# Two graph layers with Laplacian eigenvectors and routed expert feed-forward

A Trainium2 kernel in raw Bass, and a series of changes to it. Each change is traced through the code, then its result is given.

Each engine runs its own instruction stream, and counting semaphores order the streams. The first part builds a 64 by 64 Laplacian, makes it tridiagonal in 62 Householder passes shared by the vector, tensor and scalar engines through `hh_dve`, `hh_pe` and `hh_act`, and goes on to its eigenvalues and eigenvectors. Later stages loop over 16 tiles of 512 tokens: a graph layer, a router, experts, a second graph layer with batch norm, a second router and its experts. In `stage_route` the vector engine computes the gates in 25 steps counted by `dv`, the tensor engine makes the logits and turns the gates into `ps[1]`, and the sync engine stores `gT` to DRAM. In the tile loops a local `after` turns the tile index and a count per tile into the semaphore value to wait for.

## The inputs

The reference program's inputs, by name, type and shape:

~~~text
x: float32 [128, 64, 128]
adj: float32 [64, 64]
L0_gnn_W1: float32 [128, 128]
L0_gnn_b1: float32 [128]
L0_gnn_W2: float32 [128, 128]
L0_gnn_b2: float32 [128]
L0_ffn_router_w: float32 [8, 128]
L0_ffn_w1: float32 [8, 341, 128]
L0_ffn_w2: float32 [8, 128, 341]
L0_ffn_w3: float32 [8, 341, 128]
L1_gnn_W1: float32 [256, 128]
L1_gnn_b1: float32 [256]
L1_gnn_g1: float32 [256]
L1_gnn_be1: float32 [256]
L1_gnn_W2: float32 [128, 256]
L1_gnn_b2: float32 [128]
L1_gnn_g2: float32 [128]
L1_gnn_be2: float32 [128]
L1_ffn_Wr: float32 [128, 8]
L1_ffn_W1s: float32 [128, 512]
L1_ffn_b1s: float32 [512]
L1_ffn_W2s: float32 [512, 128]
L1_ffn_b2s: float32 [128]
L1_ffn_W1p: float32 [8, 128, 512]
L1_ffn_b1p: float32 [8, 512]
L1_ffn_W2p: float32 [8, 512, 128]
L1_ffn_b2p: float32 [8, 128]
~~~

## The kernel

This version passes the check below. Parts that the changes do not touch are left out, as marked.

~~~python
import numpy as np
import concourse.bass as bass
from concourse import mybir
from contextlib import ExitStack
F32 = mybir.dt.float32
ALU = mybir.AluOpType
ACT = mybir.ActivationFunctionType
AX = mybir.AxisListType
N = 64
P = 128
D = 128
STEPS = N - 2
POINTS = 8
PASSES = 7
REFINE = 3
BIG = 1e15
C_ID = 0
C_ONE = C_ID + P
C_LOW = C_ONE + P
C_SEL = C_LOW + N
C_DUP = C_SEL + N
C_PT = C_DUP + P
C_DOWN = C_PT + POINTS
C_J = C_DOWN + N
C_EXP = C_J + 1
C_COLS = C_EXP + 32
def constants():
# ... lines 28 to 37 left out
    c[:, C_EXP:C_EXP + 32] = np.tile(8 - np.arange(8), 4)
    return c
class Count:
    def __init__(self, eng, sem):
        self.eng, self.sem, self.n = eng, sem, 0
    def inc(self, ins):
        self.n += 1
        ins.then_inc(self.sem, 1)
        return self.n
    def chain(self, ins):
        self.eng.wait_ge(self.sem, self.inc(ins))
        return self.n
def hold(eng, sem, value):
    eng.wait_ge(sem, value)
    eng.nop(nofuse=True)
def eig_memory(sb, pb):
    m = {}
    for name, shape in dict(
        A=[N, N], AT=[P, N], rowsum=[P, 4], dinv=[P, 4], dd=[P, N], L=[N, N], LT=[N, N],
        Ah=[P, N], tri=[N, N], QT=[N, N], Q=[N, N], X3=[N, 3], S2=[N, 3], c=[N, 8], v=[N, 1],
        rowv=[1, N], rowu=[1, N], H=[N, N], B=[N, N], AI=[N, 2 * N],
        TB=[P, N], EB=[P, N], NE2=[P, N], lim=[P, 8], xs=[P, POINTS],
        TX=[P, N * POINTS], PV=[P, N * POINTS], RC=[P, POINTS], neg=[P, N * POINTS], cnt=[P, POINTS],
        PVC=[P, N], DM=[N, N], g=[N, N], g2=[N, N], onehot=[N, N], rf=[N, N], rb=[N, N], zf=[N, N], zb=[N, N],
        Z=[N, N], ZT=[N, N], sq=[N, N], zc=[N, 8],
        X=[N, N], XT=[N, N], R=[N, N], AX=[N, N], LD=[N, N], den=[N, N], num=[N, N], E0=[N, N], mask=[N, N],
        W=[N, N], sg=[N, 8], sc=[N, 24], UT2=[N, P],
# ... lines 65 to 67 left out
def eig_vector(nc, dve, S, C, m, ps, k1, k2, UB, UTB, AHB):
    V = nc.vector
    own = Count(dve, S("eig_dve"))
    ch = own.chain
    ident = C[0:N, C_ID:C_ID + N]
    low = C[0:N, C_LOW:C_LOW + N]
    sel = C[0:N, C_SEL:C_SEL + N]
    A, AT = m["A"], m["AT"]
# ... lines 76 to 79 left out
    V.tensor_reduce(rs[0:N, 1:2], AT[0:N, :], AX.X, ALU.add).then_inc(own.sem, 1); own.n += 1
    ch(V.tensor_tensor(m["sq"][:, :], A[:, :], ident, ALU.mult))
    ch(V.tensor_reduce(rs[0:N, 2:3], m["sq"][:, :], AX.X, ALU.add))
    ch(V.tensor_tensor(rs[0:N, 3:4], rs[0:N, 0:1], rs[0:N, 1:2], ALU.add))
# ... lines 84 to 91 left out
    ch(V.tensor_tensor(m["c"][:, 4:5], m["c"][:, 4:5], dinv[0:N, 3:4], ALU.mult))
    ch(V.tensor_scalar(m["AI"][:, 0:N], ident, m["c"][:, 4:5], None, ALU.mult))
    V.tensor_scalar(m["AI"][:, N:2 * N], ident, m["c"][:, 5:6], None, ALU.mult).then_inc(S("dinv_diag"), 1)
    ch(V.tensor_scalar(m["L"][:, :], ident, dinv[0:N, 0:1], None, ALU.mult))
    ch(V.tensor_tensor(m["L"][:, :], m["L"][:, :], A[:, :], ALU.subtract))
    ch(V.tensor_scalar(m["L"][:, :], m["L"][:, :], m["c"][:, 4:5], None, ALU.mult))
    dve.wait_ge(S("dinv_rows"), 1)
    ch(V.tensor_tensor(m["L"][:, :], m["L"][:, :], ps[0][0:N, 0:N], ALU.mult))
    V.tensor_copy(m["dd"][:, 0:1], ps[0][:, P:P + 1]).then_inc(own.sem, 1); own.n += 1
    ch(V.tensor_tensor(m["Ah"][0:N, :], AT[0:N, :], ident, ALU.add))
    ch(V.tensor_tensor(m["Ah"][N:P, :], AT[N:P, :], C[N:P, C_ID + N:C_ID + P], ALU.add))
    ch(V.tensor_scalar(m["Ah"][:, :], m["Ah"][:, :], m["dd"][:, 0:1], None, ALU.mult))
# ... lines 104 to 106 left out
    for h in (0, N):
        ch(V.tensor_tensor(AHB[h:h + N, h:h + N], m["Ah"][h:h + N, :], ps[0][h:h + N, N:2 * N], ALU.mult))
    V.tensor_copy(m["QT"][:, :], ident).then_inc(own.sem, 1); own.n += 1
    V.nop() if False else None
    dve.wait_ge(S("eig_dve"), own.n)
    V.tensor_copy(m["H"][:, :], m["L"][:, :]).then_inc(S("lap_ready"), 1)
    dve.wait_ge(S("lap_turned"), 1)
    ch(V.tensor_tensor(m["L"][:, :], m["L"][:, :], ps[1][0:N, 0:N], ALU.add))
    V.tensor_scalar(m["L"][:, :], m["L"][:, :], 0.5, None, ALU.mult).then_inc(S("lap_sym"), 1)
    hd, hp, ha = S("hh_dve"), S("hh_pe"), S("hh_act")
    ND, NP, NA = 17, 6, 2
    psA, psN, psR, psH, psB = ps[0], ps[1], ps[2], ps[3], ps[4]
    X3, S2, c = m["X3"], m["S2"], m["c"]
    dve.wait_ge(S("hh_first"), 1)
    with dve.Fori(0, STEPS) as k:
        b = k * ND
        def step(n, ins, wait=True):
            ins.then_inc(hd, 1)
            if wait:
                hold(dve, hd, b + n)
        hold(dve, hp, k * NP)
        step(1, V.tensor_copy(X3[:, 1:2], sel[:, bass.ds(k, 1)]), False)
        step(2, V.tensor_tensor(X3[:, 2:3], psA[0:N, bass.ds(k, 1)], low[:, bass.ds(k + 1, 1)], ALU.mult), False)
        step(3, V.tensor_tensor(X3[:, 0:1], psA[0:N, bass.ds(k, 1)], low[:, bass.ds(k, 1)], ALU.mult), False)
        hold(dve, hp, k * NP + 1)
        step(4, V.tensor_copy(S2[:, :], psN[0:N, 0:3]), False)
        step(5, V.tensor_scalar(c[:, 0:1], psN[0:N, 1:2], 0.0, 2.0, ALU.is_ge, ALU.mult), False)
        step(6, V.tensor_scalar(c[:, 1:2], psN[0:N, 2:3], 0.0, None, ALU.is_gt))
        hold(dve, ha, k * NA + 1)
        step(7, V.scalar_tensor_tensor(out=c[:, 2:3], in0=c[:, 0:1], scalar=-1.0, in1=c[:, 7:8],
                                       op0=ALU.add, op1=ALU.mult))
        step(8, V.scalar_tensor_tensor(out=m["v"][:, :], in0=X3[:, 1:2], scalar=c[:, 2:3], in1=X3[:, 0:1],
                                       op0=ALU.mult, op1=ALU.add), False)
        step(9, V.scalar_tensor_tensor(out=c[:, 3:4], in0=S2[:, 1:2], scalar=c[:, 2:3], in1=S2[:, 0:1],
                                       op0=ALU.mult, op1=ALU.add))
        step(10, V.tensor_scalar(c[:, 3:4], c[:, 3:4], 1e-36, None, ALU.max))
        step(11, V.reciprocal(c[:, 4:5], c[:, 3:4]))
        step(12, V.tensor_tensor(c[:, 5:6], c[:, 4:5], c[:, 1:2], ALU.mult))
        hold(dve, hp, k * NP + 2)
        step(13, V.tensor_copy(m["rowv"][:, :], psR[0:1, 0:N]), False)
        step(14, V.tensor_scalar(m["rowu"][:, :], psR[0:1, 0:N], c[0:1, 5:6], None, ALU.mult), False)
        hold(dve, hp, k * NP + 3)
        step(15, V.tensor_tensor(m["H"][:, :], ident, psH[0:N, 0:N], ALU.subtract), False)
        hold(dve, hp, k * NP + 4)
        step(16, V.tensor_copy(m["B"][:, :], psB[0:N, 0:N]), False)
        hold(dve, hp, k * NP + 6)
        step(17, V.tensor_copy(m["QT"][:, :], ps[5][0:N, 0:N]), False)
    ch(V.tensor_tensor(m["AI"][:, 0:N], psA[0:N, 0:N], ident, ALU.mult))
    V.tensor_tensor(m["AI"][:, N:2 * N], psA[0:N, 0:N], sel, ALU.mult).then_inc(S("tri_parts"), 1)
    TB, EB, NE2, lim = m["TB"], m["EB"], m["NE2"], m["lim"]
    ch(V.memset(EB[:, :], 0.0))
    dve.wait_ge(S("tri_rows"), 1)
    ch(V.tensor_copy(TB[0:N, :], ps[1][0:N, 0:N]))
    ch(V.tensor_copy(TB[N:P, :], ps[1][N:P, 0:N][:, ::-1]))
    ch(V.tensor_copy(EB[0:N, 0:N - 1], ps[1][0:N, N:2 * N - 1]))
# ... lines 162 to 171 left out
    TX = m["TX"][:, :].rearrange("p (i q) -> p i q", i=N)
    PV = m["PV"][:, :].rearrange("p (i q) -> p i q", i=N)
    RC = m["RC"]
    def pivots(link, q):
        link(V.tensor_tensor(TX[:, :, 0:q], TB[:, :].unsqueeze(2).to_broadcast([P, N, q]),
                             m["xs"][:, 0:q].unsqueeze(1).to_broadcast([P, N, q]), ALU.subtract))
        link(V.tensor_copy(PV[:, 0, 0:q], TX[:, 0, 0:q]))
        for i in range(1, N):
            link(V.reciprocal(RC[:, 0:q], PV[:, i - 1, 0:q]))
            link(V.scalar_tensor_tensor(out=PV[:, i, 0:q], in0=RC[:, 0:q], scalar=NE2[:, i - 1:i],
                                        in1=TX[:, i, 0:q], op0=ALU.mult, op1=ALU.add))
    sect = S("sect_dve")
    PER = 2 + 2 * (N - 1) + 6
    with dve.Fori(0, PASSES) as p:
        at = [0]
        def link(ins):
            at[0] += 1
            ins.then_inc(sect, 1)
            hold(dve, sect, p * PER + at[0])
        link(V.tensor_scalar(m["xs"][:, :], C[:, C_PT:C_PT + POINTS], lim[:, 4:5], lim[:, 3:4], ALU.mult, ALU.add))
        pivots(link, POINTS)
# ... lines 193 to 209 left out
    DF, DM = m["PVC"][0:N, :], m["DM"]
# ... lines 211 to 229 left out
    Z = m["Z"]
# ... lines 231 to 245 left out
    for r in range(REFINE):
        dve.wait_ge(S("gram_ready"), r + 1)
        V.tensor_copy(m["AX"][:, :], ps[1][0:N, 0:N]).then_inc(S("ax_ready"), 1)
        ch(V.tensor_tensor(R[:, :], ident, ps[0][0:N, 0:N], ALU.subtract))
        ch(V.tensor_tensor(m["sq"][:, :], ident, ps[0][0:N, 0:N], ALU.mult))
        ch(V.tensor_reduce(zc[:, 5:6], m["sq"][:, :], AX.X, ALU.add))
        ch(V.reciprocal(zc[:, 5:6], zc[:, 5:6]))
        dve.wait_ge(S("s_ready"), r + 1)
        ch(V.tensor_tensor(m["sq"][:, :], ident, ps[2][0:N, 0:N], ALU.mult))
        ch(V.tensor_reduce(zc[:, 6:7], m["sq"][:, :], AX.X, ALU.add))
        ch(V.tensor_tensor(zc[:, 7:8], zc[:, 6:7], zc[:, 5:6], ALU.mult))
        V.tensor_scalar(m["LD"][:, :], ident, zc[:, 7:8], None, ALU.mult).then_inc(S("lamdiag_ready"), 1)
        dve.wait_ge(S("lamrow_ready"), r + 1)
        ch(V.tensor_scalar(m["den"][:, :], ps[3][0:N, 0:N], zc[:, 7:8], None, ALU.subtract))
# ... lines 260 to 272 left out
        ch(V.tensor_tensor(R[:, :], R[:, :], m["E0"][:, :], ALU.add))
        V.tensor_tensor(m["LD"][:, :], R[:, :], ident, ALU.add).then_inc(S("e_ready"), 1)
        dve.wait_ge(S("x_next"), r + 1)
        V.tensor_copy(m["XT"][:, :], ps[4][0:N, N:2 * N]).then_inc(own.sem, 1); own.n += 1
# ... lines 277 to 307 left out
def eig_tensor(nc, pe, S, C, m, ps):
    T = nc.tensor
    ident, ones = C[0:N, C_ID:C_ID + N], C[0:N, C_ONE:C_ONE + P]
    def mm(out, lhsT, rhs):
        return T.matmul(out, lhsT, rhs, start=True, stop=True)
    pe.wait_ge(S("const_in"), 16)
    pe.wait_ge(S("dinv_diag"), 1)
    pe.wait_ge(S("eig_dve"), 1)
    mm(ps[0][:, 0:P], ones, m["AI"][:, :])
    mm(ps[0][:, P:P + 1], C[0:N, C_DUP:C_DUP + P], m["c"][:, 5:6]).then_inc(S("dinv_rows"), 1)
    pe.wait_ge(S("lap_ready"), 1)
    T.transpose(ps[1][0:N, 0:N], m["H"][:, :], ident).then_inc(S("lap_turned"), 1)
    pe.wait_ge(S("lap_sym"), 1)
    T.transpose(ps[0][0:N, 0:N], m["L"][:, :], ident).then_inc(S("hh_first"), 1)
    hd, hp, ha = S("hh_dve"), S("hh_pe"), S("hh_act")
    ND, NP, NA = 17, 6, 2
    with pe.Fori(0, STEPS) as k:
        b = k * ND
        hold(pe, hd, b + 3)
        mm(ps[1][0:N, 0:3], m["X3"][:, 0:1].to_broadcast([N, N]), m["X3"][:, 0:3]).then_inc(hp, 1)
        hold(pe, hd, b + 8)
        mm(ps[2][0:1, 0:N], m["v"][:, :], ident).then_inc(hp, 1)
        hold(pe, hd, b + 14)
        mm(ps[3][0:N, 0:N], m["rowv"][:, :], m["rowu"][:, :]).then_inc(hp, 1)
        hold(pe, hd, b + 15)
        hold(pe, ha, k * NA + 2)
        mm(ps[4][0:N, 0:N], m["tri"][:, :], m["H"][:, :]).then_inc(hp, 1)
        hold(pe, hd, b + 16)
        mm(ps[0][0:N, 0:N], m["H"][:, :], m["B"][:, :]).then_inc(hp, 1)
        mm(ps[5][0:N, 0:N], m["H"][:, :], m["QT"][:, :]).then_inc(hp, 1)
    pe.wait_ge(S("tri_parts"), 1)
    mm(ps[1][:, 0:P], ones, m["AI"][:, :]).then_inc(S("tri_rows"), 1)
# ... lines 340 to 343 left out
    pe.wait_ge(S("z_ready"), 1)
    T.transpose(ps[4][0:N, 0:N], m["Z"][:, :], ident).then_inc(S("z_turned"), 1)
    T.transpose(ps[6][0:N, 0:N], m["QT"][:, :], ident)
    pe.wait_ge(S("zt_ready"), 1)
    mm(ps[6][0:N, N:2 * N], m["ZT"][:, :], m["QT"][:, :])
# ... lines 349 to 361 left out
    mm(ps[0][0:N, 0:N], m["X"][:, :], m["Q"][:, :]).then_inc(S("w_ready"), 1)
    pe.wait_ge(S("ut_ready"), 1)
    mm(ps[1][:, 0:N], m["UT2"][:, :], ident)
    mm(ps[1][:, N:2 * N], C[0:N, C_DUP:C_DUP + P], m["UT2"][:, 0:N]).then_inc(S("blocks_ready"), 1)
def eig_scalar(nc, act, S, m, ps):
    act.wait_ge(S("deg_ready"), 1)
    act.wait_ge(S("eig_dve"), 1)
    nc.scalar.activation(m["c"][:, 2:4], m["c"][:, 0:2], ACT.Sqrt).then_inc(S("deg_root"), 1)
    hd, ha = S("hh_dve"), S("hh_act")
    act.wait_ge(S("hh_first"), 1)
    act.wait_ge(S("dinv_rows"), 1)
    with act.Fori(0, STEPS) as k:
        hold(act, hd, k * 17 + 4)
        nc.scalar.activation(m["c"][:, 7:8], m["S2"][:, 0:1], ACT.Sqrt).then_inc(ha, 1)
        nc.scalar.copy(m["tri"][:, :], ps[0][0:N, 0:N]).then_inc(ha, 1)
    act.wait_ge(S("znorm2"), 1)
    nc.scalar.activation(m["zc"][:, 3:4], m["zc"][:, 2:3], ACT.Sqrt).then_inc(S("znorm"), 1)
TILES = 16
PAIRS = 4
TOK = PAIRS * P
# ... lines 382 to 385 left out
EPS = 1e-5
def stage_gnn0(nc, eng, who, S, C, t, ps):
    X, XT = t["X"], t["xT"]
    ident = C[:, C_ID:C_ID + P]
    dv, pe_s, ac = S("g0_dve"), S("g0_pe"), S("g0_act")
    ND, NP, NA = 24, 4, 4
    with eng.Fori(0, TILES) as i:
        xt = X[:, bass.ds(i * PAIRS, PAIRS), :]
        def after(sem, per, n):
            hold(eng, sem, i * per + n)
        if who == "dve":
            V = nc.vector
            def layernorm(n):
                for q in range(PAIRS):
                    V.bn_stats(t["bn"][:, q, :], t["xw"][:, q, :]).then_inc(dv, 1)
                after(dv, ND, n + 4)
                for q in range(PAIRS):
                    V.bn_aggr(t["mv"][:, q, :], t["bn"][:, q, :]).then_inc(dv, 1)
                after(dv, ND, n + 8)
                V.tensor_scalar(t["sd"][:, 0:PAIRS], t["mv"][:, :, 1], EPS, None, ALU.add).then_inc(dv, 1)
# ... lines 406 to 414 left out
            ins.then_inc(dv, 1)
            after(pe_s, NP, 3)
            V.tensor_tensor(t["gm"][:, :], ps[2][:, :], t["b2row"][:, :], ALU.add).then_inc(dv, 1)
            after(pe_s, NP, 4)
            V.tensor_tensor(t["xw"][:, :, :], t["xw"][:, :, :], ps[3][:, :].rearrange("p (q d) -> p q d", q=PAIRS),
                            ALU.add).then_inc(dv, 1)
# ... lines 421 to 432 left out
        if who == "pe":
            T = nc.tensor
# ... lines 435 to 448 left out
            for q in range(PAIRS):
                ins = T.transpose(ps[4][:, q * P:(q + 1) * P], t["xh"][:, q, :], ident)
            ins.then_inc(S("g0_turned"), 1)
        if who == "act":
            A = nc.scalar
            after(dv, ND, 10)
            A.activation(t["sd"][:, 4:4 + PAIRS], t["sd"][:, 0:PAIRS], ACT.Sqrt).then_inc(ac, 1)
            after(pe_s, NP, 1)
            A.copy(t["ga"][:, :], ps[0][:, :]).then_inc(ac, 1)
            after(pe_s, NP, 2)
            A.activation(t["gh"][:, :], ps[1][:, :], ACT.Relu, bias=t["b1g0"][:, 0:1]).then_inc(ac, 1)
            after(dv, ND, 23)
            A.activation(t["sd"][:, 4:4 + PAIRS], t["sd"][:, 0:PAIRS], ACT.Sqrt).then_inc(ac, 1)
def stage_route(nc, eng, who, S, C, t, ps, layer):
    XT = t["xT"]
    ident = C[:, C_ID:C_ID + P]
    s = lambda n: S(f"r{layer}_{n}")
    dv = s("dve")
    ND = 25
    W = PAIRS * E8
    a, b, o1, o2, sc = (t["rt"][:, k, :] for k in range(5))
    v = lambda x: x.rearrange("p (q e) -> p q e", q=PAIRS)
    cols = lambda k: t["rc"][:, k, :]
    wide = lambda k: cols(k).unsqueeze(2).to_broadcast([P, PAIRS, E8])
    with eng.Fori(0, TILES) as i:
        def after(sem, per, n):
            hold(eng, sem, i * per + n)
        if who == "dve":
            V = nc.vector
            at = [0]
            def go(ins):
                at[0] += 1
                ins.then_inc(dv, 1)
                after(dv, ND, at[0])
            after(s("gates_turned"), 1, 0)
            go(V.tensor_copy(t["xr"][:, :], XT[:, bass.ds(i * TOK, TOK)]))
            after(s("logits"), 1, 1)
            go(V.tensor_copy(a, ps[0][:, 0:W]))
            go(V.tensor_reduce(cols(0), v(a), AX.X, ALU.max))
            go(V.tensor_tensor(v(a), v(a), wide(0), ALU.subtract))
            after(s("exp"), 1, 1)
            go(V.tensor_reduce(cols(1), v(b), AX.X, ALU.add))
            go(V.reciprocal(cols(2), cols(1)))
            go(V.tensor_tensor(v(b), v(b), wide(2), ALU.mult))
# ... lines 493 to 502 left out
            go(V.tensor_tensor(b, b, o1, ALU.mult))
            go(V.tensor_reduce(cols(5), v(b), AX.X, ALU.add))
            if layer == 0:
                go(V.tensor_scalar(cols(5), cols(5), 1e-9, None, ALU.add))
            else:
                go(V.tensor_copy(cols(5), cols(5)))
            go(V.reciprocal(cols(6), cols(5)))
            go(V.tensor_tensor(v(b), v(b), wide(6), ALU.mult))
            assert at[0] == ND - 1, at
            after(s("gates_turned"), 1, 1)
            after(s("gates_out"), 16, 0)
            V.tensor_copy(t["gT"][:, :], ps[1][0:E8, :]).then_inc(dv, 1)
        if who == "pe":
            T = nc.tensor
            after(dv, ND, 1)
            for q in range(PAIRS):
                ins = T.matmul(ps[0][:, q * E8:(q + 1) * E8], t["xr"][:, q * P:(q + 1) * P], t[f"wr{layer}"][:, :],
                               start=True, stop=True)
            ins.then_inc(s("logits"), 1)
            after(dv, ND, ND - 1)
            for q in range(PAIRS):
                ins = T.transpose(ps[1][0:E8, q * P:(q + 1) * P], b[:, q * E8:(q + 1) * E8], ident)
            ins.then_inc(s("gates_turned"), 1)
        if who == "act":
            after(dv, ND, 4)
            nc.scalar.activation(b, a, ACT.Exp).then_inc(s("exp"), 1)
        if who == "sp":
            after(dv, ND, ND)
            eng.dma_start(t[f"gates{layer}"][:, bass.ds(i * TOK, TOK)], t["gT"][:, :]).then_inc(s("gates_out"), 16)
def stage_experts(nc, eng, who, S, C, t, ps, layer, out=None):
    X, XT = t["X"], t["xT"]
    ident = C[:, C_ID:C_ID + P]
    s = lambda n: S(f"f{layer}_{n}")
    units = [(e, c) for e in range(E8) for c in range(3)] if layer == 0 else \
            [(e, c) for e in range(E8 + 1) for c in range(CH1)]
    NU = len(units)
    GB = t["GB"]
    NB = 2 if layer == 0 else 3
    HALF = TILES // 2
    if who == "dve":
        for n in ("gated", "y_added"):
            eng.sem_inc(s(n), NU)
    if who == "act":
        eng.sem_inc(s("act"), NU)
    if who == "pe":
        eng.sem_inc(s("down"), NU)
        eng.sem_inc(s("y_sum"), NU)
    if who == "pool":
        eng.sem_inc(s("xo_free"), NU)
    SEED = {s(n).name: NU for n in ("gated", "y_added", "act", "down", "y_sum", "xo_free")}
    def wide_of(u):
        return CH0[units[u][1]][1] if layer == 0 else P
    with eng.Fori(0, HALF) as it:
        for par in range(2):
            tile = it * 2 + par
            tk = bass.ds(it * (2 * TOK) + par * TOK, TOK)
            def after(sem, per, n, par=par):
                hold(eng, sem, it * (2 * per) + (par * per + n + SEED.get(sem.name, 0)))
            if who == "sp":
                after(s("gated"), NU, -NU)
                for e in range(E8):
                    eng.dma_start(GB[:, par, e, :], t[f"gates{layer}"][e:e + 1, tk].to_broadcast([P, TOK])
                                  ).then_inc(S(f"f{layer}_gates{par}"), 16)
                if layer == 1:
                    after(s("y_sum"), 1, -1)
                    eng.dma_start(t["g9"][:, par, :], t["gates1"][:, tk]).then_inc(S(f"f1_gates{par}"), 16)
            NG = E8 + layer
            if who == "pe":
                T = nc.tensor
                y = ps[4 + par]
                def up(u):
                    e, c = units[u]
                    w = wide_of(u)
                    if layer == 0:
                        after(s("gated"), NU, u - 1)
                        T.matmul(ps[u % 2][0:w, :], t["w1f0"][:, e, CH0[c][0]:CH0[c][0] + w], XT[:, tk],
                                 start=True, stop=True)
                        T.matmul(ps[2 + u % 2][0:w, :], t["w3f0"][:, e, CH0[c][0]:CH0[c][0] + w], XT[:, tk],
                                 start=True, stop=True).then_inc(s("up"), 1)
                    else:
                        after(s("act"), NU, u - 3)
                        T.matmul(ps[u % 4][:, :], t["w1f1"][:, e, c * P:(c + 1) * P], XT[:, tk],
                                 start=True, stop=True).then_inc(s("up"), 1)
                def down(u):
                    e, c = units[u]
                    w = wide_of(u)
                    after(s("gated"), NU, u + 1)
                    src = t["hg"][:, u % 4, :]
                    wt = t[f"w2f{layer}"]
                    last = layer == 0 and u == NU - 1
                    ins = T.matmul(y[:, :], wt[0:w, e, c, :], src[0:w, :], start=(u == 0), stop=last,
                                   skip_group_check=True)
                    ins.then_inc(s("down"), 1)
                    return ins
                for u in range(NU + 1):
                    if u < NU:
                        up(u)
                    if u >= 1:
                        down(u - 1)
                if layer == 1:
                    hold(eng, S(f"f1_gates{par}"), it * (16 * NG) + 16 * NG)
                    T.matmul(y[:, :], t["b2p"][:, :], t["g9"][:, par, :], start=False, stop=True,
                             skip_group_check=True).then_inc(s("y_sum"), 1)
                else:
                    T.nop().then_inc(s("y_sum"), 1)
                after(s("y_copied"), 1, 1)
                after(s("y_added"), 1, -1)
                for q in range(PAIRS):
                    ins = T.transpose(ps[6 + par][:, q * P:(q + 1) * P], t["ysb"][:, q * P:(q + 1) * P], ident)
                ins.then_inc(s("y_turned"), 1)
            if who == "act":
                A = nc.scalar
                for u in range(NU):
                    e, c = units[u]
                    w = wide_of(u)
                    after(s("up"), NU, u + 1)
                    if layer == 0:
                        A.activation(t["hs"][0:w, u % 2, :], ps[u % 2][0:w, :], ACT.Silu).then_inc(s("act"), 1)
                    else:
                        dst = t["hs"][:, u % 2, :]
                        after(s("gated"), NU, u - 1)
                        A.activation(dst, ps[u % 4][:, :], ACT.Gelu,
                                     bias=t["b1f1"][:, e * CH1 + c:e * CH1 + c + 1]).then_inc(s("act"), 1)
            if who == "dve":
                V = nc.vector
                for u in range(NU):
# ... lines 629 to 635 left out
                    if layer == 0:
                        V.tensor_tensor(t["ht"][u % 2][0:w, :], t["hs"][0:w, u % 2, :], ps[2 + u % 2][0:w, :],
                                        ALU.mult).then_inc(s("ht"), 1)
                        after(s("ht"), NU, u + 1)
                        V.tensor_tensor(dst, t["ht"][u % 2][0:w, :], GB[0:w, par, e, :], ALU.mult).then_inc(s("gated"), 1)
                    elif e < E8:
                        V.tensor_tensor(dst, t["hs"][:, u % 2, :], GB[:, par, e, :], ALU.mult).then_inc(s("gated"), 1)
                    else:
                        V.tensor_copy(dst, t["hs"][:, u % 2, :]).then_inc(s("gated"), 1)
                after(s("y_sum"), 1, 1)
                after(s("down"), NU, NU)
# ... lines 647 to 656 left out
                V.tensor_tensor(xo, ps[6 + par][:, :].rearrange("p (q d) -> p q d", q=PAIRS), xt,
                                ALU.add).then_inc(s("y_added"), 1)
                if layer == 0:
                    after(s("y_added"), 1, 1)
# ... lines 661 to 668 left out
def stage_gnn1_mix(nc, eng, who, S, C, t, ps):
    X = t["X"]
    dv, pe_s, ac = S("a1_dve"), S("a1_pe"), S("a1_act")
    ND, NP, NA = 13, 3, 4
    with eng.Fori(0, TILES) as i:
        tk = bass.ds(i * TOK, TOK)
        def after(sem, per, n):
            hold(eng, sem, i * per + n)
        if who == "dve":
            V = nc.vector
# ... lines 679 to 698 left out
        if who == "pe":
            T = nc.tensor
# ... lines 701 to 708 left out
        if who == "act":
            A = nc.scalar
# ... lines 711 to 718 left out
def batch_norm(nc, eng, who, S, t, n, chunks, stats, gamma, beta, out):
    if who == "dve":
        V = nc.vector
# ... lines 722 to 738 left out
        def after(sem, per, n):
            hold(eng, sem, i * per + n)
# ... lines 741 to 753 left out
def stage_gnn1_add(nc, eng, who, S, C, t, ps):
    X, XT = t["X"], t["xT"]
    ident = C[:, C_ID:C_ID + P]
    dv, pe_s, ac = S("c1_dve"), S("c1_pe"), S("c1_act")
    ND, NP, NA = 15, 2, 1
    with eng.Fori(0, TILES) as i:
        tk = bass.ds(i * TOK, TOK)
        xt = X[:, bass.ds(i * PAIRS, PAIRS), :]
        def after(sem, per, n):
            hold(eng, sem, i * per + n)
        if who == "dve":
            V = nc.vector
            V.tensor_scalar(t["gm"][:, :], XT[:, tk], t["bn2"][:, 0, 0:1], t["bn2"][:, 1, 0:1], ALU.mult,
                            ALU.add).then_inc(dv, 1)
            after(pe_s, NP, 1)
            V.tensor_tensor(t["xw"][:, :, :], ps[0][:, :].rearrange("p (q d) -> p q d", q=PAIRS), xt,
                            ALU.add).then_inc(dv, 1)
            after(dv, ND, 2)
            V.tensor_copy(xt, t["xw"][:, :, :])
            for q in range(PAIRS):
                V.bn_stats(t["bn"][:, q, :], t["xw"][:, q, :]).then_inc(dv, 1)
            after(dv, ND, 6)
            for q in range(PAIRS):
                V.bn_aggr(t["mv"][:, q, :], t["bn"][:, q, :]).then_inc(dv, 1)
            after(dv, ND, 10)
            V.tensor_scalar(t["sd"][:, 0:PAIRS], t["mv"][:, :, 1], EPS, None, ALU.add).then_inc(dv, 1)
            after(ac, NA, 1)
            V.reciprocal(t["sd"][:, 8:8 + PAIRS], t["sd"][:, 4:4 + PAIRS]).then_inc(dv, 1)
            after(dv, ND, 12)
            for q in range(PAIRS):
                ins = V.tensor_scalar(t["xh"][:, q, :], t["xw"][:, q, :], t["mv"][:, q, 0:1], t["sd"][:, 8 + q:9 + q],
                                      ALU.subtract, ALU.mult)
            ins.then_inc(dv, 1)
            after(pe_s, NP, 2)
            V.tensor_copy(XT[:, tk], ps[1][:, :]).then_inc(dv, 1)
            after(dv, ND, 14)
            V.engine_nop().then_inc(dv, 1)
        if who == "pe":
            T = nc.tensor
            for n, (src, k) in enumerate((("gm", 1), ("xh", 13))):
                after(dv, ND, k)
                for q in range(PAIRS):
                    block = t[src][:, q * P:(q + 1) * P] if src == "gm" else t[src][:, q, :]
                    ins = T.transpose(ps[n][:, q * P:(q + 1) * P], block, ident)
                ins.then_inc(pe_s, 1)
        if who == "act":
            after(dv, ND, 11)
            nc.scalar.activation(t["sd"][:, 4:4 + PAIRS], t["sd"][:, 0:PAIRS], ACT.Sqrt).then_inc(ac, 1)
WREG = 2 * E8 * HID0 + E8 * 3 * P
WREG1 = (E8 + 1) * CH1 * P * 2
HPW = 2 * TILES * TOK
def build(nc, d, out, gates):
    with ExitStack() as ctx:
        def sb(name, shape):
            return ctx.enter_context(nc.sbuf_tensor(name, shape, F32))
        sems = {}
        def S(name):
            if name not in sems:
                sems[name] = ctx.enter_context(nc.semaphore(name))
            return sems[name]
        ps = [ctx.enter_context(nc.psum_tensor(f"bank{i}", [P, 512], F32)) for i in range(8)]
        C = sb("consts", [P, C_COLS])
        hp = sb("hp", [P, HPW])
        wreg = sb("wreg", [P, max(WREG, WREG1)])
        t = dict(gates0=gates[0], gates1=gates[1])
        for name, shape in dict(
            X=[P, N, D], xT=[P, TILES * TOK], UB=[P, P], UTB=[P, P], AHB=[P, P],
# ... lines 821 to 823 left out
            xw=[P, PAIRS, D], xh=[P, PAIRS, D], gm=[P, TOK], ga=[P, TOK], gh=[P, TOK],
            bn=[P, PAIRS, 6], mv=[P, PAIRS, 2], sd=[P, 12], bnh=[P, 2, TILES * 6], bno=[P, 1, TILES * 6],
            bmv=[P, 2, 2], bsd=[P, 8], bn1=[P, 2, 2], bn2=[P, 2, 1],
            rt=[P, 5, PAIRS * E8], rc=[P, 7, PAIRS], gT=[E8, TOK],
# ... lines 828 to 830 left out
        t["ysb"] = t["ga"]
        t["HP"] = hp[:, :].rearrange("p (c t) -> p c t", c=2)
        t["GB"] = hp[:, 0:2 * E8 * TOK].rearrange("p (b e t) -> p b e t", b=2, e=E8)
        upper = 2 * E8 * TOK
        def part(rows, n, start):
            return hp[0:rows, upper + start * TOK:upper + (start + n) * TOK].rearrange("p (n t) -> p n t", n=n)
        t["g9"], t["hs"], t["hg"] = part(E8, 2, 0), part(P, 2, 2), part(P, 4, 4)
        t["xo"] = hp[:, upper + 8 * TOK:upper + 10 * TOK].rearrange("p (b q d) -> p b q d", b=2, q=PAIRS)
        at = [0]
        def piece(name, shape):
            w = shape[1]
            at[0] += w
            return hp[0:shape[0], at[0] - w:at[0]]
        m = eig_memory(piece, None)
        n1 = E8 * HID0
# ... lines 846 to 852 left out
        def program(eng, who):
# ... lines 854 to 857 left out
            if who == "pe":
                eig_tensor(nc, eng, S, C, m, ps)
                eng.wait_ge(S("small_in"), SMALL)
            if who == "act":
                eig_scalar(nc, eng, S, m, ps)
                eng.wait_ge(S("small_in"), SMALL)
            stage_gnn0(nc, eng, who, S, C, t, ps)
            stage_route(nc, eng, who, S, C, t, ps, 0)
            if who == "sp":
                eng.wait_ge(S("r0_gates_out"), 16 * TILES)
            if who == "pe":
                eng.wait_ge(S("w0_in"), W0)
                eng.wait_ge(S("r0_dve"), 25 * TILES)
            stage_experts(nc, eng, who, S, C, t, ps, 0)
            if who == "sp":
                eng.wait_ge(S("f0_down"), E8 * 3 * (TILES + 1))
                half = (E8 + 1) * CH1 * P
                eng.dma_start(t["w1f1"][:, 0:E8, :], d["w1p"]).then_inc(S("w1_in"), 16)
                eng.dma_start(t["w1f1"][:, E8, :], d["w1s"]).then_inc(S("w1_in"), 16)
                for e in range(E8):
                    eng.dma_start(t["w2f1"][:, e, :, :], d["w2p"][e].rearrange("(c f) d -> f c d", f=P)
                                  ).then_inc(S("w1_in"), 16)
                eng.dma_start(t["w2f1"][:, E8, :, :], d["w2s"].rearrange("(c f) d -> f c d", f=P)
                              ).then_inc(S("w1_in"), 16)
            stage_gnn1_mix(nc, eng, who, S, C, t, ps)
            if who == "dve":
                eng.wait_ge(S("a1_dve"), 13 * TILES)
                eng.nop().then_inc(S("bn1_stats"), 1)
            batch_norm(nc, eng, who, S, t, 1, 2, t["bnh"], t["gb1"][:, 0:2], t["gb1"][:, 2:4], t["bn1"])
            if who == "act":
                eng.wait_ge(S("bn1_ready"), 1)
            stage_gnn1_out(nc, eng, who, S, C, t, ps)
            if who == "dve":
                eng.wait_ge(S("b1_dve"), TILES)
                eng.nop().then_inc(S("bn2_stats"), 1)
            batch_norm(nc, eng, who, S, t, 2, 1, t["bno"], t["gb2"][:, 0:1], t["gb2"][:, 1:2], t["bn2"])
            if who == "dve":
                eng.wait_ge(S("bn2_ready"), 1)
            stage_gnn1_add(nc, eng, who, S, C, t, ps)
            stage_route(nc, eng, who, S, C, t, ps, 1)
            if who == "sp":
                eng.wait_ge(S("r1_gates_out"), 16 * TILES)
            if who == "pe":
                eng.wait_ge(S("w1_in"), 16 * (E8 + 3))
                eng.wait_ge(S("r1_dve"), 25 * TILES)
            stage_experts(nc, eng, who, S, C, t, ps, 1, out)
            if who == "pool":
                eng.wait_ge(S("f1_stored"), 16 * TILES)
        small = [
            (t["w1g0"][:, :], d["w1g0"]), (t["w2g0"][:, :], d["w2g0"]), (t["b1g0"][:, :], d["b1g0"]),
            *[(t["b2row"][:, q * P:(q + 1) * P], d["b2g0"].to_broadcast([P, P])) for q in range(PAIRS)],
# ... lines 909 to 915 left out
        SMALL = 16 * len(small)
        W0 = 16 * 5
        @block.sync
        def _(sp):
            sp.dma_start(C[:, :], d["consts"]).then_inc(S("const_in"), 16)
            sp.dma_start(m["A"], d["adj"]).then_inc(S("adj_in"), 16)
            sp.dma_start(m["AT"][0:N, :], d["adjT"]).then_inc(S("adj_in"), 16)
            sp.dma_start(m["AT"][N:P, :], d["adjT"]).then_inc(S("adj_in"), 16)
            for h in range(2):
                sp.dma_start(t["X"][h * N:(h + 1) * N, :, :],
                             d["x"].rearrange("(p two) n d -> two n p d", two=2)[h]).then_inc(S("x_in"), 16)
            for dst, src in small:
                sp.dma_start(dst, src).then_inc(S("small_in"), 16)
            sp.dma_start(t["w1f0"], d["w1f0"]).then_inc(S("w0_in"), 16)
            sp.dma_start(t["w3f0"], d["w3f0"]).then_inc(S("w0_in"), 16)
            for c, (a, w) in enumerate(CH0):
                sp.dma_start(t["w2f0"][0:w, :, c, :], d["w2f0"][a:a + w]).then_inc(S("w0_in"), 16)
            program(sp, "sp")
        @block.tensor
        def _(pe):
            program(pe, "pe")
        @block.vector
        def _(dve):
            program(dve, "dve")
        @block.scalar
        def _(act):
            program(act, "act")
        @block.gpsimd
        def _(pool):
            program(pool, "pool")
def kernel(x, adj, L0_gnn_W1, L0_gnn_b1, L0_gnn_W2, L0_gnn_b2, L0_ffn_router_w, L0_ffn_w1, L0_ffn_w2, L0_ffn_w3,
# ... lines 947 to 950 left out
    A = np.asarray
    def column(a, n=1):
        return A(a).reshape(n, P).T
# ... lines 954 to 965 left out
    d = {k[3:]: nc.dram_tensor(k, v.shape, F32, kind="ExternalInput").ap() for k, v in arrays.items()}
    out = nc.dram_tensor("out", (N, P, D), F32, kind="ExternalOutput").ap()
    gates = [nc.dram_tensor(f"gates{n}", (E8, TILES * TOK), F32).ap() for n in range(2)]
# ... lines 969 to 972 left out
~~~

## The check

Each version is built for the chip and then run in the instruction-level simulator with its race detector on. The run must end, and the outputs must be finite and agree with the reference within bounds. A version can fail by a data race (a PSUM bank conflict among them), a semaphore race, a deadlock, NaN or inf, wrong values, a read of memory that it has not written, or a refusal by the build. The simulator fills memory that was never written with NaN and refuses most reads of bytes that still belong to an earlier tile.

## Change 1, to the kernel above

~~~diff
--- before.py
+++ after.py
@@ -522,7 +522,7 @@
             after(dv, ND, ND - 1)
             for q in range(PAIRS):
                 ins = T.transpose(ps[1][0:E8, q * P:(q + 1) * P], b[:, q * E8:(q + 1) * E8], ident)
-            ins.then_inc(s("gates_turned"), 1)
+            ins.then_inc(s("turned"), 1)
         if who == "act":
             after(dv, ND, 4)
             nc.scalar.activation(b, a, ACT.Exp).then_inc(s("exp"), 1)
~~~

In `stage_route`, the last gate transpose of each tile now increments `turned` where it incremented `gates_turned`. Two things are to be checked: whether `gates_turned` reaches the counts that the vector engine's two waits on it ask for in each tile, and whether the copy into `t["gT"]` reads `ps[1]` only after that tile's transposes have written it.

In tile 0, `after(s("gates_turned"), 1, 0)` asks for 0 and passes. The vector engine runs the 24 steps that `assert at[0] == ND - 1, at` counts, and `dv` reaches 24. That satisfies the tensor engine's `after(dv, ND, ND - 1)`, the four transposes write `ps[1]`, and the last one raises `turned` to 1. The vector engine next asks for `gates_turned` at 1. The mark it needs was put on `turned`, which neither of its waits names, so `gates_turned` remains at 0.

The 25th increment of `dv` belongs to the copy into `t["gT"]`, behind that wait. The sync engine waits for 25 before its first store, the tensor engine for 26 before the logits of tile 1, and the scalar engine for 29. `dv` rests at 24, and only the parked vector engine can raise it.

The copy's order is not broken: the wait still precedes it in the vector stream, so `ps[1]` is not read early. The transposes have finished, yet the copy is never issued, and the kernel deadlocks in tile 0.

Verdict: it deadlocks.

Result: the version deadlocked.

~~~text
DeadlockException: Deadlock detected!
simulate(): machine quiescent with 5 timeline(s) still parked — deadlock:
  The program has branches, so an instruction said to be still to come may never run.
  Core 0: DVE is stuck at I-3431 (EventSemaphore, just before kernel.py:514): r0_gates_turned (Sem187) is 0 and must be >= 1. Nothing found on this core adds to it.
  Core 0: PE is stuck at I-519 (EventSemaphore, just before kernel.py:519): r0_dve (Sem108) is 24 and must be >= 26. DVE I-3296 (TensorCopy, kernel.py:484) adds 1 on each pass of its loop, and DVE is stuck in that loop at I-3431; 24 more instructions would add to it.
[cut]
~~~

## Change 2, to the kernel above

~~~diff
--- before.py
+++ after.py
@@ -117,18 +117,17 @@
     ND, NP, NA = 17, 6, 2
     psA, psN, psR, psH, psB = ps[0], ps[1], ps[2], ps[3], ps[4]
     X3, S2, c = m["X3"], m["S2"], m["c"]
-    dve.wait_ge(S("hh_first"), 1)
     with dve.Fori(0, STEPS) as k:
         b = k * ND
         def step(n, ins, wait=True):
             ins.then_inc(hd, 1)
             if wait:
                 hold(dve, hd, b + n)
-        hold(dve, hp, k * NP)
+        hold(dve, hp, k * NP + 1)
         step(1, V.tensor_copy(X3[:, 1:2], sel[:, bass.ds(k, 1)]), False)
         step(2, V.tensor_tensor(X3[:, 2:3], psA[0:N, bass.ds(k, 1)], low[:, bass.ds(k + 1, 1)], ALU.mult), False)
         step(3, V.tensor_tensor(X3[:, 0:1], psA[0:N, bass.ds(k, 1)], low[:, bass.ds(k, 1)], ALU.mult), False)
-        hold(dve, hp, k * NP + 1)
+        hold(dve, hp, k * NP + 2)
         step(4, V.tensor_copy(S2[:, :], psN[0:N, 0:3]), False)
         step(5, V.tensor_scalar(c[:, 0:1], psN[0:N, 1:2], 0.0, 2.0, ALU.is_ge, ALU.mult), False)
         step(6, V.tensor_scalar(c[:, 1:2], psN[0:N, 2:3], 0.0, None, ALU.is_gt))
@@ -142,14 +141,14 @@
         step(10, V.tensor_scalar(c[:, 3:4], c[:, 3:4], 1e-36, None, ALU.max))
         step(11, V.reciprocal(c[:, 4:5], c[:, 3:4]))
         step(12, V.tensor_tensor(c[:, 5:6], c[:, 4:5], c[:, 1:2], ALU.mult))
-        hold(dve, hp, k * NP + 2)
+        hold(dve, hp, k * NP + 3)
         step(13, V.tensor_copy(m["rowv"][:, :], psR[0:1, 0:N]), False)
         step(14, V.tensor_scalar(m["rowu"][:, :], psR[0:1, 0:N], c[0:1, 5:6], None, ALU.mult), False)
-        hold(dve, hp, k * NP + 3)
+        hold(dve, hp, k * NP + 4)
         step(15, V.tensor_tensor(m["H"][:, :], ident, psH[0:N, 0:N], ALU.subtract), False)
-        hold(dve, hp, k * NP + 4)
+        hold(dve, hp, k * NP + 5)
         step(16, V.tensor_copy(m["B"][:, :], psB[0:N, 0:N]), False)
-        hold(dve, hp, k * NP + 6)
+        hold(dve, hp, k * NP + 7)
         step(17, V.tensor_copy(m["QT"][:, :], ps[5][0:N, 0:N]), False)
     ch(V.tensor_tensor(m["AI"][:, 0:N], psA[0:N, 0:N], ident, ALU.mult))
     V.tensor_tensor(m["AI"][:, N:2 * N], psA[0:N, 0:N], sel, ALU.mult).then_inc(S("tri_parts"), 1)
@@ -318,7 +317,7 @@
     pe.wait_ge(S("lap_ready"), 1)
     T.transpose(ps[1][0:N, 0:N], m["H"][:, :], ident).then_inc(S("lap_turned"), 1)
     pe.wait_ge(S("lap_sym"), 1)
-    T.transpose(ps[0][0:N, 0:N], m["L"][:, :], ident).then_inc(S("hh_first"), 1)
+    T.transpose(ps[0][0:N, 0:N], m["L"][:, :], ident).then_inc(S("hh_pe"), 1)
     hd, hp, ha = S("hh_dve"), S("hh_pe"), S("hh_act")
     ND, NP, NA = 17, 6, 2
     with pe.Fori(0, STEPS) as k:
@@ -368,7 +367,7 @@
     act.wait_ge(S("eig_dve"), 1)
     nc.scalar.activation(m["c"][:, 2:4], m["c"][:, 0:2], ACT.Sqrt).then_inc(S("deg_root"), 1)
     hd, ha = S("hh_dve"), S("hh_act")
-    act.wait_ge(S("hh_first"), 1)
+    act.wait_ge(S("hh_pe"), 1)
     act.wait_ge(S("dinv_rows"), 1)
     with act.Fori(0, STEPS) as k:
         hold(act, hd, k * 17 + 4)
@@ -469,6 +468,10 @@
     a, b, o1, o2, sc = (t["rt"][:, k, :] for k in range(5))
     v = lambda x: x.rearrange("p (q e) -> p q e", q=PAIRS)
     cols = lambda k: t["rc"][:, k, :]
+    if who == "pe":
+        eng.sem_inc(s("turned"), 1)
+    if who == "sp":
+        eng.sem_inc(s("gates_out"), 1)
     wide = lambda k: cols(k).unsqueeze(2).to_broadcast([P, PAIRS, E8])
     with eng.Fori(0, TILES) as i:
         def after(sem, per, n):
@@ -480,7 +483,7 @@
                 at[0] += 1
                 ins.then_inc(dv, 1)
                 after(dv, ND, at[0])
-            after(s("gates_turned"), 1, 0)
+            after(s("turned"), 1, 1)
             go(V.tensor_copy(t["xr"][:, :], XT[:, bass.ds(i * TOK, TOK)]))
             after(s("logits"), 1, 1)
             go(V.tensor_copy(a, ps[0][:, 0:W]))
@@ -509,8 +512,8 @@
             go(V.reciprocal(cols(6), cols(5)))
             go(V.tensor_tensor(v(b), v(b), wide(6), ALU.mult))
             assert at[0] == ND - 1, at
-            after(s("gates_turned"), 1, 1)
-            after(s("gates_out"), 16, 0)
+            after(s("turned"), 1, 2)
+            after(s("gates_out"), 16, 1)
             V.tensor_copy(t["gT"][:, :], ps[1][0:E8, :]).then_inc(dv, 1)
         if who == "pe":
             T = nc.tensor
@@ -522,7 +525,7 @@
             after(dv, ND, ND - 1)
             for q in range(PAIRS):
                 ins = T.transpose(ps[1][0:E8, q * P:(q + 1) * P], b[:, q * E8:(q + 1) * E8], ident)
-            ins.then_inc(s("gates_turned"), 1)
+            ins.then_inc(s("turned"), 1)
         if who == "act":
             after(dv, ND, 4)
             nc.scalar.activation(b, a, ACT.Exp).then_inc(s("exp"), 1)
@@ -539,17 +542,18 @@
     GB = t["GB"]
     NB = 2 if layer == 0 else 3
     HALF = TILES // 2
+    SEEDED = NU + 1
     if who == "dve":
         for n in ("gated", "y_added"):
-            eng.sem_inc(s(n), NU)
+            eng.sem_inc(s(n), SEEDED)
     if who == "act":
-        eng.sem_inc(s("act"), NU)
+        eng.sem_inc(s("act"), SEEDED)
     if who == "pe":
-        eng.sem_inc(s("down"), NU)
-        eng.sem_inc(s("y_sum"), NU)
+        eng.sem_inc(s("down"), SEEDED)
+        eng.sem_inc(s("y_sum"), SEEDED)
     if who == "pool":
-        eng.sem_inc(s("xo_free"), NU)
-    SEED = {s(n).name: NU for n in ("gated", "y_added", "act", "down", "y_sum", "xo_free")}
+        eng.sem_inc(s("xo_free"), SEEDED)
+    SEED = {s(n).name: SEEDED for n in ("gated", "y_added", "act", "down", "y_sum", "xo_free")}
     def wide_of(u):
         return CH0[units[u][1]][1] if layer == 0 else P
     with eng.Fori(0, HALF) as it:
@@ -864,13 +868,13 @@
             stage_gnn0(nc, eng, who, S, C, t, ps)
             stage_route(nc, eng, who, S, C, t, ps, 0)
             if who == "sp":
-                eng.wait_ge(S("r0_gates_out"), 16 * TILES)
+                eng.wait_ge(S("r0_gates_out"), 16 * TILES + 1)
             if who == "pe":
                 eng.wait_ge(S("w0_in"), W0)
                 eng.wait_ge(S("r0_dve"), 25 * TILES)
             stage_experts(nc, eng, who, S, C, t, ps, 0)
             if who == "sp":
-                eng.wait_ge(S("f0_down"), E8 * 3 * (TILES + 1))
+                eng.wait_ge(S("f0_down"), E8 * 3 * (TILES + 1) + 1)
                 half = (E8 + 1) * CH1 * P
                 eng.dma_start(t["w1f1"][:, 0:E8, :], d["w1p"]).then_inc(S("w1_in"), 16)
                 eng.dma_start(t["w1f1"][:, E8, :], d["w1s"]).then_inc(S("w1_in"), 16)
@@ -896,7 +900,7 @@
             stage_gnn1_add(nc, eng, who, S, C, t, ps)
             stage_route(nc, eng, who, S, C, t, ps, 1)
             if who == "sp":
-                eng.wait_ge(S("r1_gates_out"), 16 * TILES)
+                eng.wait_ge(S("r1_gates_out"), 16 * TILES + 1)
             if who == "pe":
                 eng.wait_ge(S("w1_in"), 16 * (E8 + 3))
                 eng.wait_ge(S("r1_dve"), 25 * TILES)
~~~

The change replaces `hh_first` with a first increment of `hh_pe`, renames `gates_turned` to `turned`, starts several semaphores one higher, and raises wait counts by one. Two things are to be checked: whether each `hh_pe` wait in the vector loop covers the matmul whose bank is read next, and whether every wait on a seeded semaphore, `f0_down` and `gates_out` included, counts its seed.

The transpose of `L` into `ps[0]` brings `hh_pe` to 1, and each of 62 passes adds six, in the order `ps[1]`, `ps[2]`, `ps[3]`, `ps[4]`, `ps[0]`, `ps[5]`. The Trainium skill's page "TensorE: Matmul & The Clock Gate" says matmuls complete in program order. So 6k+2, 6k+3, 6k+4, 6k+5 and 6k+7 mean that `ps[1]`, `ps[2]`, `ps[3]`, `ps[4]` and `ps[5]` are written, and the vector waits ask for these before reading each bank. The opening 6k+1 covers the transpose at k = 0 and the preceding pass's `ps[0]` later. The scalar engine's wait for 1 covers the transpose too.

`turned` starts at 1 and is awaited at i+1 and i+2, meaning i and i+1 turned tiles. `gates_out` starts at 1 and is awaited at 16i+1 and 257, so every earlier store must give all sixteen.

In `stage_experts`, `after` adds `SEED`, which holds the `SEEDED` put in. `f0_down` ends at 16*NU + NU + 1 with NU = 3*E8, equal to `E8 * 3 * (TILES + 1) + 1`. Each wait counts its seed.

Verdict: it passes the check.

Result: the version passed the check.

## Change 3, on top of change 2

~~~diff
--- before.py
+++ after.py
@@ -141,14 +141,14 @@
         step(10, V.tensor_scalar(c[:, 3:4], c[:, 3:4], 1e-36, None, ALU.max))
         step(11, V.reciprocal(c[:, 4:5], c[:, 3:4]))
         step(12, V.tensor_tensor(c[:, 5:6], c[:, 4:5], c[:, 1:2], ALU.mult))
-        hold(dve, hp, k * NP + 3)
+        hold(dve, hp, k * NP + 2)
         step(13, V.tensor_copy(m["rowv"][:, :], psR[0:1, 0:N]), False)
         step(14, V.tensor_scalar(m["rowu"][:, :], psR[0:1, 0:N], c[0:1, 5:6], None, ALU.mult), False)
+        hold(dve, hp, k * NP + 3)
+        step(15, V.tensor_tensor(m["H"][:, :], ident, psH[0:N, 0:N], ALU.subtract), False)
         hold(dve, hp, k * NP + 4)
-        step(15, V.tensor_tensor(m["H"][:, :], ident, psH[0:N, 0:N], ALU.subtract), False)
-        hold(dve, hp, k * NP + 5)
         step(16, V.tensor_copy(m["B"][:, :], psB[0:N, 0:N]), False)
-        hold(dve, hp, k * NP + 7)
+        hold(dve, hp, k * NP + 6)
         step(17, V.tensor_copy(m["QT"][:, :], ps[5][0:N, 0:N]), False)
     ch(V.tensor_tensor(m["AI"][:, 0:N], psA[0:N, 0:N], ident, ALU.mult))
     V.tensor_tensor(m["AI"][:, N:2 * N], psA[0:N, 0:N], sel, ALU.mult).then_inc(S("tri_parts"), 1)
~~~

The change lowers by one the vector engine's last four `hh_pe` wait counts in the Householder loop, those ahead of steps 13, 15, 16 and 17. Two things are to be checked: whether the matmul into `ps[2]` has completed before `rowv` and `rowu` are computed from `psR`, and whether the matmul into `ps[5]` has completed before `QT` is overwritten from it.

`hh_pe` is 1 after the transpose of `L`, and pass k writes `ps[1]` at 6k+2, `ps[2]` at 6k+3, `ps[3]` at 6k+4, `ps[4]` at 6k+5, `ps[0]` at 6k+6 and `ps[5]` at 6k+7. Step 13 now waits for 6k+2, already met before step 4, so no wait covers `psR`. Only time helps: the matmul into `ps[2]` is released by step 8, and steps 9 to 12 each wait for their own completion before step 13 is issued.

Step 17 waits for 6k+6, which covers `ps[0]` and not `ps[5]`. `QT` can be overwritten too early, but this stands later in the queue.

Step 15 decides. Its wait of 6k+3 shows that `ps[2]` is written, while the matmul into `ps[3]` is held by `hold(pe, hd, b + 14)` until step 14 completes. Step 15 follows step 14 with no wait for that matmul, so it reads `psH` before that matmul has run. At k = 0 the tensor engine has written only `ps[0]`, `ps[1]` and `ps[2]`; step 15 reads a bank that was never written.

Verdict: it reads memory that it has not written, or goes out of bounds.

Result: the version read memory that it had not written, or went out of bounds.

~~~text
RuntimeError: Attempt to read data for psum tensor bank3 (id: 4) accessed memory that's uninitialized
~~~

## Change 4, to the kernel above

~~~diff
--- before.py
+++ after.py
@@ -480,7 +480,7 @@
                 at[0] += 1
                 ins.then_inc(dv, 1)
                 after(dv, ND, at[0])
-            after(s("gates_turned"), 1, 0)
+            after(s("tile_free"), 1, 0)
             go(V.tensor_copy(t["xr"][:, :], XT[:, bass.ds(i * TOK, TOK)]))
             after(s("logits"), 1, 1)
             go(V.tensor_copy(a, ps[0][:, 0:W]))
@@ -523,6 +523,7 @@
             for q in range(PAIRS):
                 ins = T.transpose(ps[1][0:E8, q * P:(q + 1) * P], b[:, q * E8:(q + 1) * E8], ident)
             ins.then_inc(s("gates_turned"), 1)
+            T.nop().then_inc(s("tile_free"), 1)
         if who == "act":
             after(dv, ND, 4)
             nc.scalar.activation(b, a, ACT.Exp).then_inc(s("exp"), 1)
~~~

In `stage_route`, the vector engine's wait at the top of each tile now names `tile_free`, which a tensor-engine `nop` increments after each tile's gate transposes. Two things are to be checked: whether `tile_free` reaches the count that each tile's wait asks for, and whether the previous tile's transposes have finished reading `b` before the next tile's writes to it.

`T.nop().then_inc(s("tile_free"), 1)` runs once per tile on the tensor engine, after the transposes of that tile are issued. The wait asks for i in tile i, thus 0 to 15, and tiles 0 to i-1 supply i increments. In tile i-1 the tensor engine needs `dv` at 25(i-1)+24, which the vector engine gives within tile i-1, so no increment depends on the wait that it serves. Each count is reached.

The Trainium skill's page "PSUM — Partial Sum Buffer" says that a `nop`'s increment can fire while a matmul is still in flight, so `tile_free` proves none of the previous tile's transposes complete. The same page says matmuls complete in program order, and `ins.then_inc(s("gates_turned"), 1)` sits on the last of the four transposes.

In tile i-1 the vector engine passes `after(s("gates_turned"), 1, 1)`, that is `gates_turned` at i, before its copy into `gT`. All reads of `b` are over by then. In tile i the first write of `b` is the scalar engine's `Exp`, which waits for `dv` at 25i+4, counted by vector steps that come after that wait.

Verdict: it passes the check.

Result: the version passed the check.
